# A change to a kernel

A Trainium2 kernel in raw Bass. Each change is traced through the code before it is run; then its result is given, and at the end why.

## The inputs

From the reference program:

~~~python
kernel_name = 'mk_adj_preln_d2_adj_r2_8a39d0'
~~~

The reference program's inputs, by name, type and shape:

~~~text
x: float32 [32, 256, 256]
adj: int32 [32, 256, 256]
L0_gnn_attn_w: float32 [3, 512]
L0_gnn_attn_b: float32 [3]
L0_gnn_W1: float32 [3, 256, 1024]
L0_gnn_b1: float32 [3, 1024]
L0_gnn_W2: float32 [3, 1024, 256]
L0_gnn_b2: float32 [3, 256]
L0_gnn_g1: float32 [3, 256]
L0_gnn_beta1: float32 [3, 256]
L0_gnn_g2: float32 [3, 256]
L0_gnn_beta2: float32 [3, 256]
L1_gnn_W: float32 [256, 256]
L1_gnn_a: float32 [512, 1]
~~~

## The kernel

This version passes the check below. Parts that the changes do not touch are left out, as marked.

~~~python
import concourse.bass as bass
from concourse import mybir
from contextlib import ExitStack
def gnn_adjacency_kernel(nc, x, adj, vectors, attn_b, w1, b1, w2, w_out, a_out, neg_mask, out):
    F32 = mybir.dt.float32
    F32R = mybir.dt.float32r
    BF16 = mybir.dt.bfloat16
    I32 = mybir.dt.int32
    ALU = mybir.AluOpType
    ACT = mybir.ActivationFunctionType
    AX = mybir.AxisListType
    P = 128
    BATCH, N, D = x.shape
    LAYERS, HIDDEN = w1.shape[0], w1.shape[2]
    GRAPHS = 2
    GROUPS = BATCH // GRAPHS
    NB = N // P
    KB = D // P
    TILES = GRAPHS * NB
    FB = HIDDEN // P
    TOK = TILES * P
    UNITS = LAYERS * GROUPS
    EPS = 1e-5
    SLOPE = 0.2
    TOP = 16
    DMA = 16
    VEC = ("w_src", "w_dst", "gamma1", "beta1", "b2", "gamma2", "beta2")
    NV = len(VEC)
# ... lines 29 to 31 left out
    def dram_group(rows, g):
        return rows[bass.ds(g * TOK, TOK), :].rearrange("(c p) d -> p c d", p=P)
    ctx = ExitStack()
    with ctx:
        def sb(name, shape, dt):
            return ctx.enter_context(nc.sbuf_tensor(name, shape, dt))
        def sem(name):
            return ctx.enter_context(nc.semaphore(name))
        state = sb("state", [P, GROUPS, TILES, D], F32)
        w1_hi = sb("w1_hi", [P, KB, HIDDEN], F32R)
        w1_lo = sb("w1_lo", [P, KB, HIDDEN], F32R)
# ... lines 43 to 45 left out
        vec = sb("vec", [P, LAYERS, NV, D], F32)
        mask = sb("mask", [P, 2, TILES, N], BF16)
        prob = sb("prob", [P, TILES, N], F32)
        x_hi = sb("x_hi", [P, TILES, D], F32R)
        x_lo = sb("x_lo", [P, TILES, D], F32R)
# ... lines 51 to 53 left out
        h_bias = sb("h_bias", [P, 2, TILES, D], F32)
        ht_hi = sb("ht_hi", [P, KB, TOK], F32R)
        ht_lo = sb("ht_lo", [P, KB, TOK], F32R)
        g_raw = sb("g_raw", [P, 2, TOK], F32)
        gt_hi = sb("gt_hi", [P, FB, TOK], F32R)
        gt_lo = sb("gt_lo", [P, FB, TOK], F32R)
# ... lines 60 to 68 left out
        neg_max = sb("neg_max", [P, TILES], F32)
        row_sum = sb("row_sum", [P, TILES], F32)
        row_inv = sb("row_inv", [P, TILES], F32)
        stats = sb("stats", [P, TILES, 6], F32)
        mean_var = sb("mean_var", [P, TILES, 2], F32)
        var_eps = sb("var_eps", [P, TILES], F32)
        rstd = sb("rstd", [P, TILES], F32)
        minus_half = sb("minus_half", [P, TILES], F32)
        top8 = sb("top8", [P, TILES, 8], F32)
        next8 = sb("next8", [P, TILES, 8], F32)
        mask_dram = nc.dram_tensor("mask_store", [GROUPS, P, TILES * N], BF16, kind="Internal").ap()
        z_ps = ctx.enter_context(nc.psum_tensor("z_ps", [P, 2, TOK], F32))
        y_ps = ctx.enter_context(nc.psum_tensor("y_ps", [P, TILES, D], F32))
        s_ps = ctx.enter_context(nc.psum_tensor("s_ps", [P, TILES, D], F32))
        t_ps = ctx.enter_context(nc.psum_tensor("t_ps", [P, 2, TOK], F32))
        const_loaded = sem("const_loaded")
        const_set = sem("const_set")
        ident_set = sem("ident_set")
        x_loaded = [sem(f"x_loaded{i}") for i in range(2)]
# ... lines 88 to 103 left out
        scores_done = sem("scores_done")
        edges_done = sem("edges_done")
        leaky_done = sem("leaky_done")
        max_done = sem("max_done")
        exp_done = sem("exp_done")
        inv_done = sem("inv_done")
        pt_done = sem("pt_done")
        pt_hi_done = sem("pt_hi_done")
        pt_split = sem("pt_split")
        agg_done = sem("agg_done")
# ... lines 114 to 124 left out
        ht_split = sem("ht_split")
# ... lines 126 to 133 left out
        xin_loaded = [sem(f"xin_loaded{i}") for i in range(2)]
        adj2_loaded = [sem(f"adj2_loaded{i}") for i in range(2)]
# ... lines 136 to 139 left out
        norm3_done = sem("norm3_done")
        mask3_done = sem("mask3_done")
        wh_done = sem("wh_done")
        wh_hi_done = sem("wh_hi_done")
# ... lines 144 to 146 left out
        kept_done = sem("kept_done")
        neg_part = sem("neg_part")
        pos_part = sem("pos_part")
        elu_exp = sem("elu_exp")
        elu_done = sem("elu_done")
        out_ready = sem("out_ready")
        out_stored = [sem(f"out_stored{i}") for i in range(2)]
        block = ctx.enter_context(nc.Block())
        def wait_alone(eng, semaphore, count):
            eng.wait_ge(semaphore, count)
            eng.nop(nofuse=True)
        CHUNKS = 4
        NORMS_IN = GROUPS
        def norm1_index(u):
            return NORMS_IN + (0 if isinstance(u, int) and u == 0 else 2 * u - 1)
        def norm2_index(t):
            last = isinstance(t, int) and t == UNITS - 1
            return NORMS_IN + 2 * t + (1 if last else 2)
        def norm3_index(d):
            return NORMS_IN + 2 * UNITS + d
# ... lines 167 to 172 left out
        def _(sp):
# ... lines 174 to 242 left out
            def load_again(d, slot):
                if isinstance(d, int) and d < 2:
                    wait_alone(sp, w_split, CHUNKS * LAYERS)
                    wait_alone(sp, res2_done, 2 * UNITS)
                else:
                    wait_alone(sp, x1_done, d - 1)
                    wait_alone(sp, mask3_done, d - 1)
                sp.dma_start(w_raw[:, slot, :].rearrange("p (c d) -> p c d", c=TILES),
                             dram_group(x_rows, d)).then_inc(xin_loaded[slot], DMA)
                sp.dma_start(h_bias[:, slot, :, :].bitcast(I32),
                             dram_group(adj_rows, d)).then_inc(adj2_loaded[slot], DMA)
            def store_out(d, slot):
                wait_alone(sp, out_ready, d + 1)
                sp.dma_start(dram_group(out_rows, d),
                             state[:, bass.ds(d, 1), :, :].rearrange("p g c d -> p (g c) d")
                             ).then_inc(out_stored[slot], DMA)
            load_again(0, 0)
            load_again(1, 1)
            with sp.Fori(0, GROUPS // 2 - 1) as i:
                for slot in range(2):
                    load_again(2 * i + slot + 2, slot)
                    store_out(2 * i + slot, slot)
            for slot in range(2):
                store_out(GROUPS - 2 + slot, slot)
            for slot in range(2):
                sp.wait_ge(out_stored[slot], DMA * (GROUPS // 2))
        @block.gpsimd
        def _(pool):
            nc.gpsimd.memset(minus_half[:, :], -0.5).then_inc(const_set, 1)
            pool.wait_ge(const_set, 1)
            def root(n):
                wait_alone(pool, aggr_done, n + 1)
                nc.gpsimd.tensor_scalar(var_eps[:, :], mean_var[:, :, 1], EPS, None, ALU.add
                                        ).then_inc(eps_done, 1)
                wait_alone(pool, eps_done, n + 1)
                nc.gpsimd.tensor_tensor(rstd[:, :], var_eps[:, :], minus_half[:, :], ALU.pow
                                        ).then_inc(rstd_done, 1)
            def row(l, name, tiles=TILES):
                return vec[:, bass.ds(l, 1), VEC.index(name), :].to_broadcast([P, tiles, D])
            def unit_state(u):
                return state[:, bass.ds(u % GROUPS, 1), :, :].rearrange("p g c d -> p (g c) d")
# ... lines 284 to 309 left out
            def step(l, t, l_next=None, l_after=None):
                if l_next is not None:
                    gather_scale(l_next, t + 1)
                if l_after is not None:
                    attend(t + 2)
                if l_next is not None:
                    gather_bias(l_next, t + 1)
                feed_scale(l, t)
# ... lines 318 to 329 left out
                step(last, t0 + g, last, last)
            step(last, UNITS - 2, last)
            step(last, UNITS - 1)
            def add_input(d, slot):
                wait_alone(pool, xin_loaded[slot], DMA * (d // 2 + 1))
                nc.gpsimd.tensor_tensor(unit_state(d), unit_state(d),
                                        w_raw[:, slot, :].rearrange("p (c d) -> p c d", c=TILES),
                                        ALU.add).then_inc(x1_done, 1)
                root(norm3_index(d))
            def add_result(d):
                wait_alone(pool, elu_done, d + 1)
                nc.gpsimd.tensor_tensor(unit_state(d), unit_state(d), prob[:, :, :], ALU.add
                                        ).then_inc(out_ready, 1)
            add_input(0, 0)
            add_input(1, 1)
            with pool.Fori(0, GROUPS // 2 - 1) as i:
                for slot in range(2):
                    add_result(2 * i + slot)
                    add_input(2 * i + slot + 2, slot)
            add_result(GROUPS - 2)
            add_result(GROUPS - 1)
        @block.scalar
        def _(act):
            def unit_state(u):
                return state[:, bass.ds(u % GROUPS, 1), :, :].rearrange("p g c d -> p (g c d)")
            with act.Fori(0, GROUPS) as g:
                act.wait_ge(in_normed, g + 1)
                nc.scalar.activation(unit_state(g), unit_state(g), ACT.Relu).then_inc(x_ready, 1)
            def edge_scores(u):
                act.wait_ge(scores_done, u + 1)
                act.wait_ge(src_done, u + 1)
                for c in range(TILES):
                    ins = nc.scalar.activation(prob[:, c, :], s_ps[:, c, :], ACT.Identity,
                                               bias=src_b[:, c:c + 1])
                ins.then_inc(edges_done, 1)
            def exps(u):
                act.wait_ge(max_done, u + 1)
                for c in range(TILES):
                    ins = nc.scalar.activation(prob[:, c, :], prob[:, c, :], ACT.Exp,
                                               bias=neg_max[:, c:c + 1],
                                               accum_out=row_sum[:, c:c + 1])
                ins.then_inc(exp_done, 1)
            def transposed_hi(u):
                if not (isinstance(u, int) and u == 0):
                    act.wait_ge(agg_done, u)
                act.wait_ge(pt_done, u + 1)
                for b in range(GRAPHS):
                    nc.scalar.activation(pt_hi[:, b, :, :].rearrange("p j i -> p (j i)"),
                                         t_ps[:, b, :], ACT.Copy).then_inc(pt_hi_done, 1)
            def h_hi(v, func=ACT.Copy, base=0):
                if not base:
                    if not (isinstance(v, int) and v == 0):
                        act.wait_ge(z_done, FB * v)
                act.wait_ge(ht_done, v + base + 1)
                for k in range(KB):
                    nc.scalar.activation(ht_hi[:, k, :], t_ps[:, k, :], func).then_inc(ht_hi_done, 1)
# ... lines 386 to 399 left out
            def step(l, t, gathers=True, attends=True):
                for f in range(FB):
                    if f == 2 and gathers:
                        transposed_hi(t + 1)
                    gelu(l, t, f)
                if attends:
                    edge_scores(t + 2)
                    exps(t + 2)
                if gathers:
                    h_hi(t + 1)
# ... lines 410 to 423 left out
            step(last, UNITS - 2, attends=False)
            step(last, UNITS - 1, gathers=False, attends=False)
            act.wait_ge(wo_loaded, 2 * DMA)
            nc.scalar.activation(w1_hi[:, 0, 0:KB * D], g_raw[:, 0, :], ACT.Copy
                                 ).then_inc(wo_hi_done, 1)
            def project_hi(d):
                if not (isinstance(d, int) and d == 0):
                    act.wait_ge(agg_done, UNITS + d)
                for b in range(2):
                    act.wait_ge(wh_done, 2 * d + b + 1)
                    nc.scalar.activation(x_hi[:, 2 * b:2 * b + 2, :], y_ps[:, 2 * b:2 * b + 2, :],
                                         ACT.Copy).then_inc(wh_hi_done, 1)
            def elu(d):
                act.wait_ge(neg_part, d + 1)
                for c in range(TILES):
                    ins = nc.scalar.activation(s_ps[:, c, :], s_ps[:, c, :], ACT.Relu,
                                               scale=row_inv[:, c:c + 1])
                ins.then_inc(pos_part, 1)
                nc.scalar.activation(prob[:, :, :], prob[:, :, :], ACT.Exp).then_inc(elu_exp, 1)
            def relu_hi(d):
                if not (isinstance(d, int) and d == 0):
                    act.wait_ge(wh_done, 2 * d)
                h_hi(d, ACT.Relu, UNITS)
            relu_hi(0)
            project_hi(0)
            with act.Fori(0, GROUPS - 1) as d:
                edge_scores(UNITS + d)
                exps(UNITS + d)
                relu_hi(d + 1)
                transposed_hi(UNITS + d)
                elu(d)
                project_hi(d + 1)
            d = GROUPS - 1
            edge_scores(UNITS + d)
            exps(UNITS + d)
            transposed_hi(UNITS + d)
            elu(d)
        @block.tensor
        def _(pe):
            def split_product(out_ap, pairs, first=True, last=True):
                for n, (l_hi, l_lo, r_hi, r_lo) in enumerate(pairs):
                    nc.tensor.matmul(out_ap, l_hi, r_hi, start=(first and n == 0), stop=False)
                    nc.tensor.matmul(out_ap, l_hi, r_lo, start=False, stop=False)
                    ins = nc.tensor.matmul(out_ap, l_lo, r_hi, start=False,
                                           stop=(last and n == len(pairs) - 1))
                return ins
            def scores(u, slot=None):
                if slot is None:
                    pe.wait_ge(mask_loaded, DMA * (u + 1))
                    slot = u % 2
                pe.wait_ge(dst_done, u + 1)
                for c in range(TILES):
                    first = c // NB * NB
                    nc.tensor.matmul(s_ps[:, c, :], neg_diag[:, :],
                                     mask[:, bass.ds(slot, 1), c, :].rearrange("p s n -> p (s n)"),
                                     start=True, stop=False)
                    for j in range(NB):
                        cols = s_ps[:, c, j * P:(j + 1) * P]
                        for part in (dst_hi, dst_lo):
                            ins = nc.tensor.matmul(
                                cols, part[:, first + j:first + j + 1].to_broadcast([P, P]),
                                ident_r[:, :], start=False,
                                stop=(part is dst_lo and j == NB - 1))
                ins.then_inc(scores_done, 1)
            def transpose_prob(u, ready):
                pe.wait_ge(ready[0], ready[1])
                for b in range(GRAPHS):
                    for j in range(NB):
                        for i in range(NB):
                            at = j * N + i * P
                            ins = nc.tensor.transpose(t_ps[:, b, at:at + P],
                                                      prob[:, b * NB + i, j * P:(j + 1) * P],
                                                      ident[:, :])
                ins.then_inc(pt_done, 1)
            def aggregate(u):
                pe.wait_ge(pt_split, GRAPHS * (u + 1))
                pe.wait_ge(x_split, u + 1)
                for b in range(GRAPHS):
                    for i in range(NB):
                        at = slice(i * P, (i + 1) * P)
                        ins = split_product(s_ps[:, b * NB + i, :],
                                            [(pt_hi[:, b, j, at], pt_lo[:, b, j, at],
                                              x_hi[:, b * NB + j, :], x_lo[:, b * NB + j, :])
                                             for j in range(NB)])
                ins.then_inc(agg_done, 1)
            def transpose_h(ready):
                pe.wait_ge(ready[0], ready[1])
                for k in range(KB):
                    for c in range(TILES):
                        ins = nc.tensor.transpose(t_ps[:, k, c * P:(c + 1) * P],
                                                  h[:, c, k * P:(k + 1) * P], ident[:, :])
                ins.then_inc(ht_done, 1)
# ... lines 516 to 533 left out
            def step(t, gathers=True, attends=True):
                for f in range(FB):
                    if f == 2 and gathers:
                        transpose_prob(t + 1, (exp_done, t + 2))
                    if f == 4 and gathers:
                        aggregate(t + 1)
                    expand(t, f)
                if attends:
                    pe.wait_ge(res1_done, t + 2)
                    scores(t + 2)
                contract(t, 0)
                contract(t, 1)
                contract(t, 2)
                if gathers:
                    transpose_h((h_done, t + 2))
                contract(t, 3)
# ... lines 550 to 567 left out
            def project(d):
                pe.wait_ge(ht_split, KB * (UNITS + d + 1))
                if not (isinstance(d, int) and d == 0):
                    pe.wait_ge(dst_done, UNITS + d)
                    pe.wait_ge(x_split, UNITS + d)
                for c in range(TILES):
                    at = slice(c * P, (c + 1) * P)
                    ins = split_product(y_ps[:, c, :],
                                        [(ht_hi[:, k, at], ht_lo[:, k, at],
                                          w1_hi[:, 0, k * D:(k + 1) * D],
                                          w1_lo[:, 0, k * D:(k + 1) * D]) for k in range(KB)])
                    if c % 2:
                        ins.then_inc(wh_done, 1)
            def final_scores(d):
                pe.wait_ge(mask3_done, d + 1)
                scores(UNITS + d, d % 2)
            pe.wait_ge(wo_split, 1)
            transpose_h((norm3_done, 1))
            project(0)
            with pe.Fori(0, GROUPS - 1) as d:
                final_scores(d)
                pe.wait_ge(pt_split, GRAPHS * (UNITS + d))
                transpose_h((norm3_done, d + 2))
                project(d + 1)
                pe.wait_ge(ht_split, KB * (UNITS + d + 2))
                transpose_prob(UNITS + d, (kept_done, d + 1))
                aggregate(UNITS + d)
            d = GROUPS - 1
            final_scores(d)
            transpose_prob(UNITS + d, (kept_done, d + 1))
            aggregate(UNITS + d)
        @block.vector
        def _(dve):
            def unit_state(u):
                return state[:, bass.ds(u % GROUPS, 1), :, :].rearrange("p g c d -> p (g c) d")
            def tile_state(u, c):
                return state[:, bass.ds(u % GROUPS, 1), c, :].rearrange("p g d -> p (g d)")
            def moments(n, rows):
                for c in range(TILES):
                    ins = nc.vector.bn_stats(stats[:, c, :], rows(c))
# ... lines 608 to 621 left out
            def enter(g, slot, k):
                dve.wait_ge(adj_loaded[slot], DMA * (k + 1))
                edges = h_bias[:, slot, :, :].bitcast(I32)
                for i in range(NB):
                    own = edges[:, i:TILES:NB, i * P:(i + 1) * P]
                    ins = nc.vector.tensor_tensor(own, own, ident[:, :].unsqueeze(1).to_broadcast(
                        [P, GRAPHS, P]), ALU.add)
                ins.then_inc(adj_eye, 1)
                wait_alone(dve, x_loaded[slot], DMA * (k + 1))
                for c in range(TILES):
                    ins = nc.vector.bn_stats(stats[:, c, :], tile_state(g, c))
                ins.then_inc(stats_done, 1)
                wait_alone(dve, stats_done, g + 1)
                for c in range(TILES):
                    ins = nc.vector.bn_aggr(mean_var[:, c, :], stats[:, c, :])
                ins.then_inc(aggr_done, 1)
                dve.wait_ge(adj_eye, g + 1)
                nc.vector.tensor_scalar(mask[:, slot, :, :], edges, 0.0, 1.0, ALU.is_gt,
                                        ALU.subtract).then_inc(mask_made, 1)
                normalise(g, lambda c: tile_state(g, c), lambda c: tile_state(g, c), in_normed)
            with dve.Fori(0, GROUPS // 2) as k:
                for slot in range(2):
                    enter(2 * k + slot, slot, k)
            def node_products(rows, s, w):
                unused = prob[:, :, :].bitcast(BF16).rearrange("p c (s n) -> p c s n", s=2)
                for c in range(TILES):
                    ins = nc.vector.scalar_tensor_tensor(
                        unused[:, c, s, :], rows(c), 1.0, w, ALU.mult, ALU.mult,
                        accum_out=src_dst[:, s, c:c + 1])
                return ins
            def node_scores_end(u, ins, bias):
                ins.then_inc(node_scores, 1)
                dve.wait_ge(node_scores, u + 1)
                nc.vector.tensor_copy(dst_hi[:, :], src_dst[:, 1, :]).then_inc(dst_hi_done, 1)
                if bias is None:
                    nc.vector.tensor_copy(src_b[:, :], src_dst[:, 0, :]).then_inc(src_done, 1)
                else:
                    nc.vector.tensor_scalar(src_b[:, :], src_dst[:, 0, :], bias, None, ALU.add
                                            ).then_inc(src_done, 1)
                dve.wait_ge(dst_hi_done, u + 1)
                nc.vector.tensor_tensor(dst_lo[:, :], src_dst[:, 1, :], dst_hi[:, :].bitcast(F32),
                                        ALU.subtract).then_inc(dst_done, 1)
            def layer_row(l, name):
                return vec[:, bass.ds(l, 1), VEC.index(name), :].rearrange("p l d -> p (l d)")
# ... lines 666 to 670 left out
            def target_scores(l, u):
                ins = node_products(lambda c: tile_state(u, c), 1, layer_row(l, "w_dst"))
                node_scores_end(u, ins, ab_col[:, bass.ds(l, 1)])
# ... lines 674 to 677 left out
            def row_max(u):
                dve.wait_ge(edges_done, u + 1)
                nc.vector.scalar_tensor_tensor(prob[:, :, :], prob[:, :, :], SLOPE, prob[:, :, :],
                                               ALU.mult, ALU.max).then_inc(leaky_done, 1)
                dve.wait_ge(leaky_done, u + 1)
                nc.vector.tensor_reduce(neg_max[:, :], prob[:, :, :], AX.X, ALU.max, negate=True
                                        ).then_inc(max_done, 1)
            def transposed_low(u):
                for b in range(GRAPHS):
                    dve.wait_ge(pt_hi_done, GRAPHS * u + b + 1)
                    nc.vector.tensor_tensor(
                        pt_lo[:, b, :, :].rearrange("p j i -> p (j i)"), t_ps[:, b, :],
                        pt_hi[:, b, :, :].rearrange("p j i -> p (j i)").bitcast(F32),
                        ALU.subtract).then_inc(pt_split, 1)
            def invert(u):
                dve.wait_ge(exp_done, u + 1)
                nc.vector.reciprocal(row_inv[:, :], row_sum[:, :]).then_inc(inv_done, 1)
# ... lines 695 to 705 left out
            def norm1_moments(u):
                wait_alone(dve, res1_done, u + 1)
                moments(norm1_index(u), lambda c: h[:, c, :])
            def norm1(u):
                normalise(norm1_index(u), lambda c: h[:, c, :], lambda c: h[:, c, :], norm1_done)
# ... lines 711 to 742 left out
            def step(t, gathers=True, l_after=None):
                for f in range(FB):
                    if gathers:
                        if f == 2:
                            transposed_low(t + 1)
                            invert(t + 1)
                        if f == 5:
                            residual1(t + 1)
                        if f == 6:
                            norm1_moments(t + 1)
                    if l_after is not None:
                        if f == 3:
                            source_scores(l_after, t + 2)
                        if f == 4:
                            target_scores(l_after, t + 2)
                    feed_low(t, f)
                if gathers:
                    norm1(t + 1)
                if l_after is not None:
                    row_max(t + 2)
                residual2(t, 0)
                if gathers:
                    h_low(t + 1)
                residual2(t, 1)
                norm2_moments(t)
                if l_after is not None:
                    x_low(t + 2)
                norm2(t)
# ... lines 771 to 792 left out
            step(UNITS - 2)
            step(UNITS - 1, gathers=False)
            dve.wait_ge(wo_hi_done, 1)
            nc.vector.tensor_tensor(w1_lo[:, 0, 0:KB * D], g_raw[:, 0, :],
                                    w1_hi[:, 0, 0:KB * D].bitcast(F32), ALU.subtract
                                    ).then_inc(wo_split, 1)
            def norm3_moments(d):
                wait_alone(dve, x1_done, d + 1)
                moments(norm3_index(d), lambda c: tile_state(d, c))
            def norm3(d):
                dve.wait_ge(ht_done, UNITS + d)
                normalise(norm3_index(d), lambda c: tile_state(d, c), lambda c: h[:, c, :],
                          norm3_done)
            def relu_low(d):
                for k in range(KB):
                    dve.wait_ge(ht_hi_done, KB * (UNITS + d) + k + 1)
                    nc.vector.scalar_tensor_tensor(ht_lo[:, k, :], t_ps[:, k, :], 0.0,
                                                   ht_hi[:, k, :].bitcast(F32), ALU.max,
                                                   ALU.subtract).then_inc(ht_split, 1)
            def project_low(d):
                for b in range(2):
                    dve.wait_ge(wh_hi_done, 2 * d + b + 1)
                    ins = nc.vector.tensor_tensor(
                        x_lo[:, 2 * b:2 * b + 2, :], y_ps[:, 2 * b:2 * b + 2, :],
                        x_hi[:, 2 * b:2 * b + 2, :].bitcast(F32), ALU.subtract)
                ins.then_inc(x_split, 1)
            def final_mask(d, slot, k):
                dve.wait_ge(adj2_loaded[slot], DMA * (k + 1))
                dve.wait_ge(scores_done, UNITS + d - 1)
                nc.vector.tensor_scalar(mask[:, slot, :, :], h_bias[:, slot, :, :].bitcast(I32),
                                        0.0, 1.0, ALU.is_gt, ALU.subtract).then_inc(mask3_done, 1)
            def keep_top(d):
                spare = g_raw[:, :, :].rearrange("p s (c n) -> p (s c) n", n=N)
                for c in range(TILES):
                    ins = nc.vector.max(top8[:, c, :], prob[:, c, :])
                ins.then_inc(top8_done, 1)
                wait_alone(dve, top8_done, d + 1)
                for c in range(TILES):
                    ins = nc.vector.match_replace(spare[:, c, :], top8[:, c, :], prob[:, c, :], -1.0)
                ins.then_inc(replaced, 1)
                wait_alone(dve, replaced, d + 1)
                for c in range(TILES):
                    ins = nc.vector.max(next8[:, c, :], spare[:, c, :])
                ins.then_inc(next8_done, 1)
                dve.wait_ge(next8_done, d + 1)
                kth = TOP - 8 - 1
                for c in range(TILES):
                    ins = nc.vector.scalar_tensor_tensor(prob[:, c, :], prob[:, c, :],
                                                         next8[:, c, kth:kth + 1], prob[:, c, :],
                                                         ALU.is_ge, ALU.mult)
                ins.then_inc(kept_done, 1)
            def negative_part(d):
                dve.wait_ge(agg_done, UNITS + d + 1)
                wait_alone(dve, inv_done, UNITS + d + 1)
                for c in range(TILES):
                    ins = nc.vector.tensor_scalar(prob[:, c, :], s_ps[:, c, :], row_inv[:, c:c + 1],
                                                  0.0, ALU.mult, ALU.min)
                ins.then_inc(neg_part, 1)
            def join_parts(d):
                dve.wait_ge(pos_part, d + 1)
                dve.wait_ge(elu_exp, d + 1)
                for b in range(2):
                    at = slice(2 * b, 2 * b + 2)
                    ins = nc.vector.scalar_tensor_tensor(prob[:, at, :], prob[:, at, :], -1.0,
                                                         s_ps[:, at, :], ALU.add, ALU.add)
                ins.then_inc(elu_done, 1)
            def project_scores(d):
                if not (isinstance(d, int) and d == 0):
                    dve.wait_ge(out_ready, d)
                dve.wait_ge(wh_done, 2 * d + 2)
                node_products(lambda c: y_ps[:, c, :], 0, vec[:, 0, 0, :])
                ins = node_products(lambda c: y_ps[:, c, :], 1, vec[:, 0, 1, :])
                node_scores_end(UNITS + d, ins, None)
            dve.wait_ge(wo_loaded, 2 * DMA)
            norm3_moments(0)
            norm3(0)
            relu_low(0)
            project_low(0)
            final_mask(0, 0, 0)
            project_scores(0)
            def final_step(d, slot_next, k_next):
                u = UNITS + d
                row_max(u)
                norm3_moments(d + 1)
                invert(u)
                keep_top(d)
                norm3(d + 1)
                relu_low(d + 1)
                transposed_low(u)
                negative_part(d)
                project_low(d + 1)
                final_mask(d + 1, slot_next, k_next)
                join_parts(d)
                project_scores(d + 1)
            with dve.Fori(0, GROUPS // 2 - 1) as k:
                final_step(2 * k, 1, k)
                final_step(2 * k + 1, 0, k + 1)
            final_step(GROUPS - 2, 1, GROUPS // 2 - 1)
            d = GROUPS - 1
            row_max(UNITS + d)
            invert(UNITS + d)
            keep_top(d)
            transposed_low(UNITS + d)
            negative_part(d)
            join_parts(d)
def kernel(**inputs):
    import numpy as np
    import concourse.bacc as bacc
    from concourse import mybir as mb
    from concourse.bass_utils import run_bass_kernel_spmd
    get = {k: np.ascontiguousarray(v) for k, v in inputs.items()}
    layers, d2 = get["L0_gnn_attn_w"].shape
    d = d2 // 2
    w = get["L0_gnn_attn_w"]
    vectors = np.stack([w[:, :d], w[:, d:], get["L0_gnn_g1"], get["L0_gnn_beta1"], get["L0_gnn_b2"],
                        get["L0_gnn_g2"], get["L0_gnn_beta2"]], axis=1).reshape(-1)
    b1 = get["L0_gnn_b1"]
    b1_cols = b1.reshape(layers, -1, 128).transpose(2, 0, 1).reshape(128, -1)
    eye = np.eye(128, dtype=np.float32)
    arrays = {
        "x": get["x"], "adj": get["adj"], "vectors": vectors, "attn_b": get["L0_gnn_attn_b"],
        "w1": get["L0_gnn_W1"], "b1": b1_cols, "w2": get["L0_gnn_W2"], "w_out": get["L1_gnn_W"],
        "a_out": get["L1_gnn_a"].reshape(-1),
        "diagonals": np.concatenate([eye, eye * np.float32(9e15)], axis=1),
    }
    nc = bacc.Bacc("TRN2", target_bir_lowering=False, num_devices=1)
    arrays = {f"in_{k}": np.ascontiguousarray(v) for k, v in arrays.items()}
    args = [nc.dram_tensor(k, a.shape, mb.dt.from_np(a.dtype), kind="ExternalInput").ap()
            for k, a in arrays.items()]
    out = nc.dram_tensor("out_x", get["x"].shape, mb.dt.float32, kind="ExternalOutput").ap()
    gnn_adjacency_kernel(nc, *args, out)
    r = run_bass_kernel_spmd(nc, [arrays], core_ids=[0])
    return r.results[0]["out_x"]
~~~

## The check

Each version is built for the chip and then run in the instruction-level simulator with its race detector on. The run must end, and the outputs must be finite and agree with the reference within bounds. A version can fail by a data race, a semaphore race, a deadlock, NaN or inf, wrong values, a read of memory that it has not written, or a refusal by the build. The simulator fills memory that was never written with NaN and refuses most reads of bytes that still belong to an earlier tile. The race detector takes semaphore waits and drains, with what follows from them, as order. Queue order serves between TensorE's matmuls and transposes, except in the row-tile case below; on another engine it does not order a compute instruction's write after an earlier compute instruction's read, whatever the distance. It also counts as data races, when nothing orders them, two engines on one PSUM bank and 32-partition quadrant, reads included; two matmuls from different row tiles of one tiling mode into one bank and quadrant; and two Pool instructions in which different Q7 cores both read or both write the same 16 partitions, the cores being counted from each operand's start partition. A wait on an engine's compute instruction covers its earlier compute instructions. Most reads of SBUF or PSUM bytes last written under another tensor's name are refused, padding included.

## Change 1, to the kernel above

~~~diff
--- before.py
+++ after.py
@@ -69,6 +69,7 @@
         neg_max = sb("neg_max", [P, TILES], F32)
         row_sum = sb("row_sum", [P, TILES], F32)
         row_inv = sb("row_inv", [P, TILES], F32)
+        neg_inv = sb("neg_inv", [P, TILES], F32)
         stats = sb("stats", [P, TILES, 6], F32)
         mean_var = sb("mean_var", [P, TILES, 2], F32)
         var_eps = sb("var_eps", [P, TILES], F32)
@@ -81,6 +82,14 @@
         y_ps = ctx.enter_context(nc.psum_tensor("y_ps", [P, TILES, D], F32))
         s_ps = ctx.enter_context(nc.psum_tensor("s_ps", [P, TILES, D], F32))
         t_ps = ctx.enter_context(nc.psum_tensor("t_ps", [P, 2, TOK], F32))
+        wh_hi = [gt_hi[:, 2 * i:2 * i + 2, :].rearrange("p f (c d) -> p (f c) d", d=D)
+                 for i in range(2)]
+        wh_lo = [gt_lo[:, 2 * i:2 * i + 2, :].rearrange("p f (c d) -> p (f c) d", d=D)
+                 for i in range(2)]
+        elu = [vec[:, 1 + i, 0:TILES, :] for i in range(2)]
+        wh_unused = vec[:, 0, 2:2 + TILES, :].bitcast(BF16).rearrange("p c (s n) -> p c s n", s=2)
+        agg_ps = z_ps[:, :, :].rearrange("p b (c d) -> p (b c) d", d=D)
+        wo_hi, wo_lo = w1_hi[:, 0, :], w1_lo[:, 0, :]
         const_loaded = sem("const_loaded")
         const_set = sem("const_set")
         ident_set = sem("ident_set")
@@ -107,6 +116,7 @@
         max_done = sem("max_done")
         exp_done = sem("exp_done")
         inv_done = sem("inv_done")
+        neg_inv_done = sem("neg_inv_done")
         pt_done = sem("pt_done")
         pt_hi_done = sem("pt_hi_done")
         pt_split = sem("pt_split")
@@ -152,6 +162,12 @@
         out_ready = sem("out_ready")
         out_stored = [sem(f"out_stored{i}") for i in range(2)]
         block = ctx.enter_context(nc.Block())
+        def final_steps(eng, step):
+            step(0, 0)
+            with eng.Fori(0, GROUPS // 2 - 1) as i:
+                step(2 * i + 1, 1)
+                step(2 * i + 2, 0)
+            step(GROUPS - 1, 1)
         def wait_alone(eng, semaphore, count):
             eng.wait_ge(semaphore, count)
             eng.nop(nofuse=True)
@@ -258,12 +274,15 @@
                              ).then_inc(out_stored[slot], DMA)
             load_again(0, 0)
             load_again(1, 1)
-            with sp.Fori(0, GROUPS // 2 - 1) as i:
+            load_again(2, 0)
+            with sp.Fori(0, GROUPS // 2 - 2) as i:
                 for slot in range(2):
-                    load_again(2 * i + slot + 2, slot)
                     store_out(2 * i + slot, slot)
-            for slot in range(2):
-                store_out(GROUPS - 2 + slot, slot)
+                    load_again(2 * i + slot + 3, 1 - slot)
+            store_out(GROUPS - 4, 0)
+            load_again(GROUPS - 1, 1)
+            for d in range(GROUPS - 3, GROUPS):
+                store_out(d, d % 2)
             for slot in range(2):
                 sp.wait_ge(out_stored[slot], DMA * (GROUPS // 2))
         @block.gpsimd
@@ -330,24 +349,41 @@
                 step(last, t0 + g, last, last)
             step(last, UNITS - 2, last)
             step(last, UNITS - 1)
-            def add_input(d, slot):
-                wait_alone(pool, xin_loaded[slot], DMA * (d // 2 + 1))
+            def add_input(d, slot, k):
+                wait_alone(pool, xin_loaded[slot], DMA * (k + 1))
                 nc.gpsimd.tensor_tensor(unit_state(d), unit_state(d),
                                         w_raw[:, slot, :].rearrange("p (c d) -> p c d", c=TILES),
                                         ALU.add).then_inc(x1_done, 1)
-                root(norm3_index(d))
-            def add_result(d):
+            def final_mask(d, slot, k):
+                wait_alone(pool, adj2_loaded[slot], DMA * (k + 1))
+                wait_alone(pool, scores_done, UNITS + d - 1)
+                nc.gpsimd.tensor_scalar(mask[:, slot, :, :], h_bias[:, slot, :, :].bitcast(I32),
+                                        0.0, 1.0, ALU.is_gt, ALU.subtract).then_inc(mask3_done, 1)
+            def add_result(d, slot):
                 wait_alone(pool, elu_done, d + 1)
-                nc.gpsimd.tensor_tensor(unit_state(d), unit_state(d), prob[:, :, :], ALU.add
+                nc.gpsimd.tensor_tensor(unit_state(d), unit_state(d), elu[slot], ALU.add
                                         ).then_inc(out_ready, 1)
-            add_input(0, 0)
-            add_input(1, 1)
-            with pool.Fori(0, GROUPS // 2 - 1) as i:
-                for slot in range(2):
-                    add_result(2 * i + slot)
-                    add_input(2 * i + slot + 2, slot)
-            add_result(GROUPS - 2)
-            add_result(GROUPS - 1)
+            def final_step(k, p):
+                last = isinstance(k, int) and k == GROUPS - 1
+                if not last:
+                    root(norm3_index(k + 1))
+                    final_mask(k + 1, 1 - p, (k + 1) // 2)
+                if not (isinstance(k, int) and k == 0):
+                    add_result(k - 1, 1 - p)
+                if not (isinstance(k, int) and k + 2 >= GROUPS):
+                    add_input(k + 2, p, (k + 2) // 2)
+            add_input(0, 0, 0)
+            root(norm3_index(0))
+            final_mask(0, 0, 0)
+            add_input(1, 1, 0)
+            final_step(0, 0)
+            with pool.Fori(0, GROUPS // 2 - 2) as i:
+                final_step(2 * i + 1, 1)
+                final_step(2 * i + 2, 0)
+            final_step(GROUPS - 3, 1)
+            final_step(GROUPS - 2, 0)
+            final_step(GROUPS - 1, 1)
+            add_result(GROUPS - 1, 1)
         @block.scalar
         def _(act):
             def unit_state(u):
@@ -358,6 +394,8 @@
             def edge_scores(u):
                 act.wait_ge(scores_done, u + 1)
                 act.wait_ge(src_done, u + 1)
+                if not (isinstance(u, int) and u == 0):
+                    act.wait_ge(pt_done, u)
                 for c in range(TILES):
                     ins = nc.scalar.activation(prob[:, c, :], s_ps[:, c, :], ACT.Identity,
                                                bias=src_b[:, c:c + 1])
@@ -424,40 +462,41 @@
             step(last, UNITS - 2, attends=False)
             step(last, UNITS - 1, gathers=False, attends=False)
             act.wait_ge(wo_loaded, 2 * DMA)
-            nc.scalar.activation(w1_hi[:, 0, 0:KB * D], g_raw[:, 0, :], ACT.Copy
+            nc.scalar.activation(wo_hi[:, 0:KB * D], g_raw[:, 0, :], ACT.Copy
                                  ).then_inc(wo_hi_done, 1)
-            def project_hi(d):
-                if not (isinstance(d, int) and d == 0):
-                    act.wait_ge(agg_done, UNITS + d)
+            def project_hi(d, p):
                 for b in range(2):
                     act.wait_ge(wh_done, 2 * d + b + 1)
-                    nc.scalar.activation(x_hi[:, 2 * b:2 * b + 2, :], y_ps[:, 2 * b:2 * b + 2, :],
-                                         ACT.Copy).then_inc(wh_hi_done, 1)
-            def elu(d):
-                act.wait_ge(neg_part, d + 1)
-                for c in range(TILES):
-                    ins = nc.scalar.activation(s_ps[:, c, :], s_ps[:, c, :], ACT.Relu,
+                    nc.scalar.activation(wh_hi[p][:, 2 * b:2 * b + 2, :],
+                                         y_ps[:, 2 * b:2 * b + 2, :], ACT.Copy
+                                         ).then_inc(wh_hi_done, 1)
+            def elu_parts(d, p):
+                act.wait_ge(agg_done, UNITS + d + 1)
+                act.wait_ge(neg_inv_done, d + 1)
+                if not (isinstance(d, int) and d < 2):
+                    act.wait_ge(out_ready, d - 1)
+                for c in range(TILES):
+                    nc.scalar.activation(elu[p][:, c, :], agg_ps[:, c, :], ACT.Relu,
+                                         scale=neg_inv[:, c:c + 1]).then_inc(neg_part, 1)
+                for c in range(TILES):
+                    ins = nc.scalar.activation(agg_ps[:, c, :], agg_ps[:, c, :], ACT.Relu,
                                                scale=row_inv[:, c:c + 1])
                 ins.then_inc(pos_part, 1)
-                nc.scalar.activation(prob[:, :, :], prob[:, :, :], ACT.Exp).then_inc(elu_exp, 1)
-            def relu_hi(d):
-                if not (isinstance(d, int) and d == 0):
-                    act.wait_ge(wh_done, 2 * d)
-                h_hi(d, ACT.Relu, UNITS)
-            relu_hi(0)
-            project_hi(0)
-            with act.Fori(0, GROUPS - 1) as d:
-                edge_scores(UNITS + d)
-                exps(UNITS + d)
-                relu_hi(d + 1)
-                transposed_hi(UNITS + d)
-                elu(d)
-                project_hi(d + 1)
-            d = GROUPS - 1
-            edge_scores(UNITS + d)
-            exps(UNITS + d)
-            transposed_hi(UNITS + d)
-            elu(d)
+                act.wait_ge(neg_part, TILES * (d + 1))
+                nc.scalar.activation(elu[p], elu[p], ACT.Exp, scale=-1.0).then_inc(elu_exp, 1)
+            def final_step(k, p):
+                exps(UNITS + k)
+                if not (isinstance(k, int) and k == GROUPS - 1):
+                    h_hi(k + 1, ACT.Relu, UNITS)
+                    project_hi(k + 1, 1 - p)
+                transposed_hi(UNITS + k)
+                if not (isinstance(k, int) and k == GROUPS - 1):
+                    edge_scores(UNITS + k + 1)
+                elu_parts(k, p)
+            h_hi(0, ACT.Relu, UNITS)
+            project_hi(0, 0)
+            edge_scores(UNITS)
+            final_steps(act, final_step)
         @block.tensor
         def _(pe):
             def split_product(out_ap, pairs, first=True, last=True):
@@ -495,15 +534,15 @@
                                                       prob[:, b * NB + i, j * P:(j + 1) * P],
                                                       ident[:, :])
                 ins.then_inc(pt_done, 1)
-            def aggregate(u):
+            def aggregate(u, to=s_ps, feat_hi=x_hi, feat_lo=x_lo):
                 pe.wait_ge(pt_split, GRAPHS * (u + 1))
                 pe.wait_ge(x_split, u + 1)
                 for b in range(GRAPHS):
                     for i in range(NB):
                         at = slice(i * P, (i + 1) * P)
-                        ins = split_product(s_ps[:, b * NB + i, :],
+                        ins = split_product(to[:, b * NB + i, :],
                                             [(pt_hi[:, b, j, at], pt_lo[:, b, j, at],
-                                              x_hi[:, b * NB + j, :], x_lo[:, b * NB + j, :])
+                                              feat_hi[:, b * NB + j, :], feat_lo[:, b * NB + j, :])
                                              for j in range(NB)])
                 ins.then_inc(agg_done, 1)
             def transpose_h(ready):
@@ -574,28 +613,29 @@
                     at = slice(c * P, (c + 1) * P)
                     ins = split_product(y_ps[:, c, :],
                                         [(ht_hi[:, k, at], ht_lo[:, k, at],
-                                          w1_hi[:, 0, k * D:(k + 1) * D],
-                                          w1_lo[:, 0, k * D:(k + 1) * D]) for k in range(KB)])
+                                          wo_hi[:, k * D:(k + 1) * D],
+                                          wo_lo[:, k * D:(k + 1) * D]) for k in range(KB)])
                     if c % 2:
                         ins.then_inc(wh_done, 1)
-            def final_scores(d):
+            def final_scores(d, p):
                 pe.wait_ge(mask3_done, d + 1)
-                scores(UNITS + d, d % 2)
+                scores(UNITS + d, p)
+            def final_step(k, p):
+                more = not (isinstance(k, int) and k == GROUPS - 1)
+                if more:
+                    pe.wait_ge(pt_split, GRAPHS * (UNITS + k))
+                    transpose_h((norm3_done, k + 2))
+                    project(k + 1)
+                    pe.wait_ge(ht_split, KB * (UNITS + k + 2))
+                transpose_prob(UNITS + k, (kept_done, k + 1))
+                if more:
+                    final_scores(k + 1, 1 - p)
+                aggregate(UNITS + k, agg_ps, wh_hi[p], wh_lo[p])
             pe.wait_ge(wo_split, 1)
             transpose_h((norm3_done, 1))
             project(0)
-            with pe.Fori(0, GROUPS - 1) as d:
-                final_scores(d)
-                pe.wait_ge(pt_split, GRAPHS * (UNITS + d))
-                transpose_h((norm3_done, d + 2))
-                project(d + 1)
-                pe.wait_ge(ht_split, KB * (UNITS + d + 2))
-                transpose_prob(UNITS + d, (kept_done, d + 1))
-                aggregate(UNITS + d)
-            d = GROUPS - 1
-            final_scores(d)
-            transpose_prob(UNITS + d, (kept_done, d + 1))
-            aggregate(UNITS + d)
+            final_scores(0, 0)
+            final_steps(pe, final_step)
         @block.vector
         def _(dve):
             def unit_state(u):
@@ -642,8 +682,8 @@
             with dve.Fori(0, GROUPS // 2) as k:
                 for slot in range(2):
                     enter(2 * k + slot, slot, k)
-            def node_products(rows, s, w):
-                unused = prob[:, :, :].bitcast(BF16).rearrange("p c (s n) -> p c s n", s=2)
+            prob_unused = prob[:, :, :].bitcast(BF16).rearrange("p c (s n) -> p c s n", s=2)
+            def node_products(rows, s, w, unused=prob_unused):
                 for c in range(TILES):
                     ins = nc.vector.scalar_tensor_tensor(
                         unused[:, c, s, :], rows(c), 1.0, w, ALU.mult, ALU.mult,
@@ -793,8 +833,8 @@
             step(UNITS - 2)
             step(UNITS - 1, gathers=False)
             dve.wait_ge(wo_hi_done, 1)
-            nc.vector.tensor_tensor(w1_lo[:, 0, 0:KB * D], g_raw[:, 0, :],
-                                    w1_hi[:, 0, 0:KB * D].bitcast(F32), ALU.subtract
+            nc.vector.tensor_tensor(wo_lo[:, 0:KB * D], g_raw[:, 0, :],
+                                    wo_hi[:, 0:KB * D].bitcast(F32), ALU.subtract
                                     ).then_inc(wo_split, 1)
             def norm3_moments(d):
                 wait_alone(dve, x1_done, d + 1)
@@ -809,30 +849,25 @@
                     nc.vector.scalar_tensor_tensor(ht_lo[:, k, :], t_ps[:, k, :], 0.0,
                                                    ht_hi[:, k, :].bitcast(F32), ALU.max,
                                                    ALU.subtract).then_inc(ht_split, 1)
-            def project_low(d):
+            def project_low(d, p):
                 for b in range(2):
                     dve.wait_ge(wh_hi_done, 2 * d + b + 1)
                     ins = nc.vector.tensor_tensor(
-                        x_lo[:, 2 * b:2 * b + 2, :], y_ps[:, 2 * b:2 * b + 2, :],
-                        x_hi[:, 2 * b:2 * b + 2, :].bitcast(F32), ALU.subtract)
+                        wh_lo[p][:, 2 * b:2 * b + 2, :], y_ps[:, 2 * b:2 * b + 2, :],
+                        wh_hi[p][:, 2 * b:2 * b + 2, :].bitcast(F32), ALU.subtract)
                 ins.then_inc(x_split, 1)
-            def final_mask(d, slot, k):
-                dve.wait_ge(adj2_loaded[slot], DMA * (k + 1))
-                dve.wait_ge(scores_done, UNITS + d - 1)
-                nc.vector.tensor_scalar(mask[:, slot, :, :], h_bias[:, slot, :, :].bitcast(I32),
-                                        0.0, 1.0, ALU.is_gt, ALU.subtract).then_inc(mask3_done, 1)
-            def keep_top(d):
-                spare = g_raw[:, :, :].rearrange("p s (c n) -> p (s c) n", n=N)
+            def top_eight(d):
                 for c in range(TILES):
                     ins = nc.vector.max(top8[:, c, :], prob[:, c, :])
                 ins.then_inc(top8_done, 1)
                 wait_alone(dve, top8_done, d + 1)
                 for c in range(TILES):
-                    ins = nc.vector.match_replace(spare[:, c, :], top8[:, c, :], prob[:, c, :], -1.0)
+                    ins = nc.vector.match_replace(rest[:, c, :], top8[:, c, :], prob[:, c, :], -1.0)
                 ins.then_inc(replaced, 1)
+            def keep_top(d):
                 wait_alone(dve, replaced, d + 1)
                 for c in range(TILES):
-                    ins = nc.vector.max(next8[:, c, :], spare[:, c, :])
+                    ins = nc.vector.max(next8[:, c, :], rest[:, c, :])
                 ins.then_inc(next8_done, 1)
                 dve.wait_ge(next8_done, d + 1)
                 kth = TOP - 8 - 1
@@ -841,60 +876,50 @@
                                                          next8[:, c, kth:kth + 1], prob[:, c, :],
                                                          ALU.is_ge, ALU.mult)
                 ins.then_inc(kept_done, 1)
-            def negative_part(d):
-                dve.wait_ge(agg_done, UNITS + d + 1)
-                wait_alone(dve, inv_done, UNITS + d + 1)
-                for c in range(TILES):
-                    ins = nc.vector.tensor_scalar(prob[:, c, :], s_ps[:, c, :], row_inv[:, c:c + 1],
-                                                  0.0, ALU.mult, ALU.min)
-                ins.then_inc(neg_part, 1)
-            def join_parts(d):
+            def join_parts(d, p):
                 dve.wait_ge(pos_part, d + 1)
                 dve.wait_ge(elu_exp, d + 1)
                 for b in range(2):
                     at = slice(2 * b, 2 * b + 2)
-                    ins = nc.vector.scalar_tensor_tensor(prob[:, at, :], prob[:, at, :], -1.0,
-                                                         s_ps[:, at, :], ALU.add, ALU.add)
+                    ins = nc.vector.scalar_tensor_tensor(elu[p][:, at, :], elu[p][:, at, :], -1.0,
+                                                         agg_ps[:, at, :], ALU.add, ALU.add)
                 ins.then_inc(elu_done, 1)
             def project_scores(d):
-                if not (isinstance(d, int) and d == 0):
-                    dve.wait_ge(out_ready, d)
                 dve.wait_ge(wh_done, 2 * d + 2)
-                node_products(lambda c: y_ps[:, c, :], 0, vec[:, 0, 0, :])
-                ins = node_products(lambda c: y_ps[:, c, :], 1, vec[:, 0, 1, :])
+                node_products(lambda c: y_ps[:, c, :], 0, vec[:, 0, 0, :], wh_unused)
+                ins = node_products(lambda c: y_ps[:, c, :], 1, vec[:, 0, 1, :], wh_unused)
                 node_scores_end(UNITS + d, ins, None)
+            rest = g_raw[:, :, :].rearrange("p s (c n) -> p (s c) n", n=N)
             dve.wait_ge(wo_loaded, 2 * DMA)
             norm3_moments(0)
             norm3(0)
             relu_low(0)
-            project_low(0)
-            final_mask(0, 0, 0)
+            project_low(0, 0)
             project_scores(0)
-            def final_step(d, slot_next, k_next):
-                u = UNITS + d
+            def final_step(k, p):
+                u = UNITS + k
+                more = not (isinstance(k, int) and k == GROUPS - 1)
+                if more:
+                    norm3_moments(k + 1)
                 row_max(u)
-                norm3_moments(d + 1)
+                if not (isinstance(k, int) and k == 0):
+                    join_parts(k - 1, 1 - p)
+                if more:
+                    norm3(k + 1)
                 invert(u)
-                keep_top(d)
-                norm3(d + 1)
-                relu_low(d + 1)
+                dve.wait_ge(inv_done, u + 1)
+                nc.vector.tensor_scalar(neg_inv[:, :], row_inv[:, :], -1.0, None, ALU.mult
+                                        ).then_inc(neg_inv_done, 1)
+                top_eight(k)
+                if more:
+                    relu_low(k + 1)
+                keep_top(k)
+                if more:
+                    project_low(k + 1, 1 - p)
+                    project_scores(k + 1)
                 transposed_low(u)
-                negative_part(d)
-                project_low(d + 1)
-                final_mask(d + 1, slot_next, k_next)
-                join_parts(d)
-                project_scores(d + 1)
-            with dve.Fori(0, GROUPS // 2 - 1) as k:
-                final_step(2 * k, 1, k)
-                final_step(2 * k + 1, 0, k + 1)
-            final_step(GROUPS - 2, 1, GROUPS // 2 - 1)
-            d = GROUPS - 1
-            row_max(UNITS + d)
-            invert(UNITS + d)
-            keep_top(d)
-            transposed_low(UNITS + d)
-            negative_part(d)
-            join_parts(d)
+            final_steps(dve, final_step)
+            join_parts(GROUPS - 1, 1)
 def kernel(**inputs):
     import numpy as np
     import concourse.bacc as bacc
~~~

### Trace

1. The hunks in order.
- New SBUF `neg_inv`, semaphore `neg_inv_done`.
- New views: `wh_hi`/`wh_lo` on `gt_hi`/`gt_lo`, `elu` on `vec[:, 1 + i, 0:TILES, :]`, `wh_unused` on `vec` layer 0 rows 2 to 5, `agg_ps` on `z_ps`, `wo_hi`/`wo_lo` on `w1_hi`/`w1_lo`.
- Helper `final_steps`: step 0, pairs, step GROUPS-1.
- SP: a third load is issued ahead, loads follow stores.
- Pool: takes `final_mask`; `add_result` adds `elu[slot]`; new order.
- ACT: `edge_scores` waits `pt_done`; `project_hi` loses its `agg_done` wait; `elu_parts` replaces `negative_part` plus `elu`.
- PE: `aggregate` goes to `agg_ps`; `final_scores(k + 1)` precedes `aggregate(k)`.
- DVE: junk output goes to `wh_unused`; `keep_top` is split; `join_parts` runs one step later.

2. Sizes and views. TILES = 4 makes N = 256, TOK = 512. `gt_hi[:, 2i:2i+2, :]` is [P, 2, 512], regrouped to [P, 4, 256]. `agg_ps` is four 1 KiB tiles over the two 2 KiB banks of `z_ps`; each output stays in one bank. `elu` needs LAYERS of at least 3, and the input list gives L0_gnn_W1 as [3, 256, 1024]. `neg_inv` adds 16 bytes per partition.

3. SP trips. Loads 0, 1, 2; then store 0, load 3, store 1, load 4; the final trip ends with load GROUPS-2; then store GROUPS-4, load GROUPS-1 and three stores. Slots match parity. `load_again(2, 0)` waits `x1_done` 1 and `mask3_done` 1, so both slot-0 buffers have been consumed. Does Pool hang on load 3? Pool in `final_step(1, 1)` does `add_result(0)` before `add_input(3)`, and store 0 needs only `out_ready` 1, so that cycle is absent.

4. Deadlock over one middle trip k. DVE `norm3_moments(k + 1)` needs `x1_done` k+2, given by Pool step k-1 after `add_result(k-2)`, whose `join_parts(k-2)` ran in DVE step k-1. ACT `exps(k)` needs `row_max(k)`; `h_hi(k+1)` needs PE's transpose after `norm3(k+1)`; `project_hi(k+1)` needs `relu_low(k+1)`; PE `transpose_prob(k)` needs `keep_top(k)`. `final_scores(k+1)` needs `project_scores(k+1)`, which DVE issues before `transposed_low(k)`. `aggregate(k)` then gets `pt_split`. No cycle.

5. Mask slots. Pool waits `scores_done` at UNITS + d - 1, so the scores of unit UNITS+d-2, the last readers of slot d % 2, are complete. `tensor_scalar` on Pool reads and writes only SBUF, so the ban on PSUM for that engine is not touched.

6. `prob`. Does `edge_scores(k+1)` overwrite rows PE still transposes? `act.wait_ge(pt_done, u)` with u = UNITS+k+1 covers `transpose_prob` of unit UNITS+k; DVE's reads precede `kept_done`, which PE waited for. In the layers, `transposed_hi(t + 1)` already asks for the same `pt_done` t+2.

7. `s_ps`. `final_scores(k+1)` follows `kept_done` k+1, and DVE passed `edges_done` before that, so ACT's reads of the same banks are over.

8. `wh_hi` without the removed `agg_done` wait. `project_hi(k+1, 1-p)` overwrites what `aggregate(k-1)` read. `act.wait_ge(wh_done, 2 * d + b + 1)` waits on PE instructions queued after that aggregate, which closes it. For d = 0 and 1, the same wait follows the last `contract` reads of `gt_hi`.

9. `y_ps` banks. Bank b gets `wh_done` after its second tile; ACT reads it, then DVE reads after `wh_hi_done`. `project_scores` follows both `wh_hi_done` waits. PE's next `project` waits `dst_done`. No shared bank.

10. `agg_ps` across engines. `aggregate(k+1)` waits `pt_split` from `transposed_low(k+1)`, queued after `join_parts(k)`, which waited `pos_part` and `elu_exp`. PE, ACT and DVE take turns.

11. `agg_ps` inside ACT. `elu_parts` issues four reads:
`nc.scalar.activation(elu[p][:, c, :], agg_ps[:, c, :], ACT.Relu, scale=neg_inv[:, c:c + 1]).then_inc(neg_part, 1)`
then four in-place writes:
`nc.scalar.activation(agg_ps[:, c, :], agg_ps[:, c, :], ACT.Relu, scale=row_inv[:, c:c + 1])`.
Is each write ordered after the read of the same tile? For c = 0 at d = 0 the read is instruction 1 and the write instruction 5, with instructions 2, 3 and 4 between and no wait among them. The only wait for the reads, `act.wait_ge(neg_part, TILES * (d + 1))`, stands after the second loop and guards the `Exp`. At the first write, `neg_part` has not been waited for.

12. Does anything else order the pair? The waits at the top (`agg_done`, `neg_inv_done`, `out_ready`) precede the reads. The Trainium skill calls the ScalarE queue strict FIFO, which gives issue order; the check states that queue order off TensorE does not order a write after an earlier read, whatever the distance. No drain is issued. The removed version had DVE read `s_ps` in `negative_part` and ACT wait `neg_part` before its in-place Relu; that wait has moved behind the write. The pair therefore stays unordered on the first trip, and on every trip.

13. Remaining places. `elu[p]`: ACT waits `out_ready` d-1 before reusing it after `add_result(d-2)`. `row_inv` and `neg_inv`: `join_parts(k-1)` waits `pos_part` before `invert(k)`. `wh_unused`: layer-0 rows were last read before `x1_done`, which DVE waited for; no refused read, since the name stays `vec`. `neg_inv` is written after `inv_done`. Maths: exp(-relu(-x)) - 1 + relu(x) is ELU, so values hold where the order does.

14. Forecast: the unordered read and write of `agg_ps` in `elu_parts`, certain on every schedule, should be reported as a data race in the first final step. No deadlock is expected first.

Verdict before the run: it fails with a data race (chance of passing: 6 in 100).

### Result

The version passed the check.

## Why change 1 passed

A near version deadlocked:

~~~text
DeadlockException: Deadlock detected!
simulate(): machine quiescent with 29 timeline(s) still parked — deadlock:
  core 0 I-1348: parked on SemWait { wait: SyncWait { sync_type: semaphore, id: 126, ant_name: Some("max_done"), wait_mode: sem_ge_reg, wait_value: None, wait_reg: Some("Activation_tmp_1302") }, receive_overhead_ns: 8 }
  core 0 I-2748: parked on SemWait { wait: SyncWait { sync_type: semaphore, id: 162, ant_name: Some("norm3_done"), wait_mode: sem_ge_reg, wait_value: None, wait_reg: Some("PE_tmp_2745") }, receive_overhead_ns: 29 }
[cut]
~~~

From that version to this one:

~~~diff
--- before.py
+++ after.py
@@ -369,11 +369,8 @@
                     root(norm3_index(k + 1))
                     final_mask(k + 1, 1 - p, (k + 1) // 2)
-                if isinstance(k, int):
-                    if k + 2 < GROUPS:
-                        add_input(k + 2, p, (k + 2) // 2)
-                else:
-                    add_input(k + 2, p, (k + 2) // 2)
                 if not (isinstance(k, int) and k == 0):
                     add_result(k - 1, 1 - p)
+                if not (isinstance(k, int) and k + 2 >= GROUPS):
+                    add_input(k + 2, p, (k + 2) // 2)
             add_input(0, 0, 0)
             root(norm3_index(0))
~~~

The place most easily broken is the Pool order inside `final_step`. SP issues `load_again(3, 1)` only after `store_out(0, 0)`, which waits `out_ready` 1, and that increment comes from `add_result(0)`. In this version `add_result(k - 1, 1 - p)` stands before `add_input(k + 2, p, (k + 2) // 2)`, so at k = 1 the result is added before Pool waits for load 3.

The near version had the two reversed. Pool then waited on `xin_loaded[1]` in `add_input(3)`, load 3 sat behind store 0, and store 0 waited for the `add_result(0)` queued behind that wait. This cycle comes from the code. `x1_done` stays at 3, so DVE likely stops in `norm3_moments(3)`, ahead of `row_max(UNITS + 2)` and `norm3(3)`. That fits the message: I-1348 is parked on `max_done` (likely `exps`), and I-2748 on `norm3_done` (likely `transpose_h`). The printed diff changes only this order and the form of the guard.

The other exposed place is `elu_parts`, where ACT reads `agg_ps` and then overwrites it. The run reported no race there. No printed line states an order for that pair, so the pass shows acceptance without showing the reason.

On a chip. No chip run of this version is shown, and a pass in the simulator leaves that open.

The trace in hindsight. Step 14 went wrong in treating `nc.scalar.activation(agg_ps[:, c, :], agg_ps[:, c, :], ACT.Relu,` as a sure reported race. Step 11 quotes the lines correctly: the `neg_part` wait does stand after the writes. The step from "no wait between" to "will be reported" rested on the check's sentence about queue order, and the result did not bear that step out for this ScalarE pair. The Trainium skill's PSUM page gives strict FIFO for ScalarE queues, which by itself states issue order only. Why the detector did not report the pair is not printed, so no certainty of a pass on this point could be had from the code. "Certain on every schedule" claimed too much. The removed wait that step 12 cites guarded DVE reads against ACT writes; after the change both accesses are on ACT, a different case.

Step 3 did reach the decisive Pool order.

To carry over. When a software-pipelined loop moves loads behind stores, check on each engine that the work releasing a store is queued before the wait for the load behind that store. A same-engine ScalarE read followed by an in-place overwrite, as in `elu_parts`, did not by itself bring a race report here.
